# A change to a kernel

A Trainium2 kernel in raw Bass for eight cores. Each change is traced through the code before it is run; then its result is given, and at the end why.

## The inputs

From the reference program:

~~~python
kernel_name = 'mk_prb_d1_jaxref_1024_598236'
def setup_inputs(seed: int = 0):
    np.random.seed(seed)
    _w = jnp.asarray
    def _L0_attn_setup():
        import jax, jax.numpy as jnp
        import numpy as np
        D = 1024
        key = jax.random.key(seed)
        ks = jax.random.split(key, 7)
        s = D ** (-0.5)
        return {'x': jax.random.normal(ks[0], (8, 2048, D), dtype=jnp.float32), 'Wq': jax.random.normal(ks[1], (D, D), dtype=jnp.float32) * s, 'bq': jax.random.normal(ks[2], (D,), dtype=jnp.float32) * 0.01, 'Wk': jax.random.normal(ks[3], (D, D), dtype=jnp.float32) * s, 'bk': jax.random.normal(ks[4], (D,), dtype=jnp.float32) * 0.01, 'Wv': jax.random.normal(ks[5], (D, D), dtype=jnp.float32) * s, 'bv': jax.random.normal(ks[6], (D,), dtype=jnp.float32) * 0.01}
    _L0_attn_in = _L0_attn_setup()
    def _L0_ffn_setup():
        import jax, jax.numpy as jnp
        import numpy as np
        B, S, H, E = (2, 8192, 1024, 8)
        SCALE = 0.5
        key = jax.random.key(seed)
        k1, k2 = jax.random.split(key)
        x = jax.random.normal(k1, (B, S, H), dtype=jnp.float32)
        gate_w = jax.random.normal(k2, (E, H), dtype=jnp.float32) * 0.02
        coeff = SCALE * (1.0 + 0.05 * jnp.arange(E, dtype=jnp.float32))
        expert_w = coeff[:, None, None] * jnp.eye(H, dtype=jnp.float32)
        return {'x': x, 'gate_w': gate_w, 'expert_w': expert_w}
    _L0_ffn_in = _L0_ffn_setup()
    _d = {
        "L0_attn_x": _L0_attn_in["x"],
        "L0_attn_Wq": _L0_attn_in["Wq"],
        "L0_attn_bq": _L0_attn_in["bq"],
        "L0_attn_Wk": _L0_attn_in["Wk"],
        "L0_attn_bk": _L0_attn_in["bk"],
        "L0_attn_Wv": _L0_attn_in["Wv"],
        "L0_attn_bv": _L0_attn_in["bv"],
        "L0_ffn_gate_w": _L0_ffn_in["gate_w"],
        "L0_ffn_expert_w": _L0_ffn_in["expert_w"],
    }
    _x0 = _d["L0_attn_x"]
    _d["L0_attn_x"] = jax.random.normal(jax.random.fold_in(jax.random.key(seed), 1), (8, 4096, 1024), dtype=_x0.dtype)
    del _x0
    return _d
~~~

## The kernel

This version passes the check below. Parts that the changes do not touch are left out, as marked.

~~~python
import contextlib
import numpy as np
import ml_dtypes
import concourse.bass as bass
import concourse.mybir as mybir
from concourse.bass_utils import run_bass_kernel_spmd
F32 = mybir.dt.float32
BF16 = mybir.dt.bfloat16
U32 = mybir.dt.uint32
Act = mybir.ActivationFunctionType
Alu = mybir.AluOpType
AX = mybir.AxisListType.X
D = 1024
NDC = 8
E = 8
C_ONE, C_ZERO, C_EPS = range(3)
CONST_VALS = [1.0, 0.0, 1e-5]
KB = 1024
NXR = 11
NRING = 20
NPR = 6
NV1 = 9
NV2 = 7
LAG = 20
def build_nc(S=4096):
    NT = S // 128
    NW = S // 512
    NQS = S // 256
    HP = NT // 2
    G = HP * NQS
    ND = G // 2
    NCT = NT + E - 1
    NGR = 3 * NCT
    EST = 161
    NPC = 4 * E
    nc = bass.Bass("TRN2", target_bir_lowering=False, dynamic_dma_scratch_size=4096)
    x_h = nc.dram_tensor("x", [S, D], F32, kind="ExternalInput").ap()
    wq_h = nc.dram_tensor("wq", [D, D], F32, kind="ExternalInput").ap()
    wk_h = nc.dram_tensor("wk", [D, D], F32, kind="ExternalInput").ap()
    wvT_h = nc.dram_tensor("wvT", [D, D], F32, kind="ExternalInput").ap()
    ewl_h = nc.dram_tensor("ewl", [E * 2 * 128, 4096], F32, kind="ExternalInput").ap()
    gw_h = nc.dram_tensor("gw", [E, D], F32, kind="ExternalInput").ap()
    bqc_h = nc.dram_tensor("bqc", [128, 8], F32, kind="ExternalInput").ap()
    bkc_h = nc.dram_tensor("bkc", [128, 8], F32, kind="ExternalInput").ap()
    bv_h = nc.dram_tensor("bv", [1, D], F32, kind="ExternalInput").ap()
    cst_h = nc.dram_tensor("cst", [128, 8], F32, kind="ExternalInput").ap()
    i8_h = nc.dram_tensor("i8", [128, 8], F32, kind="ExternalInput").ap()
    idmb_h = nc.dram_tensor("idmb", [128, 128], BF16, kind="ExternalInput").ap()
    rc_h = nc.dram_tensor("rc", [128, 3 * NCT + 129], F32, kind="ExternalInput").ap()
    uo_h = nc.dram_tensor("uo", [128, 256], BF16, kind="ExternalInput").ap()
    out_h = nc.dram_tensor("out", [S + 256, D], F32, kind="ExternalOutput").ap()
    s_QT = nc.dram_tensor("s_QT", [NQS, 128, NDC * 256], BF16, kind="Internal").ap()
    s_V = nc.dram_tensor("s_V", [HP, 128, 2 * D], BF16, kind="Internal").ap()
    s_xnb = nc.dram_tensor("s_xnb", [S, D], BF16, kind="Internal").ap()
    s_w = nc.dram_tensor("s_w", [E * 2 * 128, 4096], BF16, kind="Internal").ap()
    gwrep = [bass.AP(gw_h.tensor, D * e, [[0, 128], [1, D]]) for e in range(E)]
    bvrep = bass.AP(bv_h.tensor, 0, [[0, 128], [1, D]])
    with contextlib.ExitStack() as _es:
        def sb(name, shape, dt):
            return _es.enter_context(nc.sbuf_tensor(name, shape, dt))
        def sem(name):
            return _es.enter_context(nc.semaphore(name))
        def at(name, shape, dt, kb):
            return nc.alloc_sbuf_tensor_at(name, shape, dt, offset=int(kb * KB) - 64)
        consts = sb("consts", [128, 8], F32)
        identb = sb("identb", [128, 128], BF16)
# ... lines 67 to 77 left out
        rstd = sb("rstd", [128, NT], F32)
        lnv = sb("lnv", [128, 4], F32)
        a1 = sb("a1", [128, NT], F32)
        nb = sb("nb", [128, NT], F32)
        bs = sb("bs", [128, 2 * 12], F32)
        gd = sb("gd", [128, NT * E], F32)
        mx = sb("mx", [128, 2], F32)
        linv = sb("linv", [128, 2], F32)
        gmx = sb("gmx", [128, NT], F32)
        KT = at("KT", [128, NDC * S], BF16, 20)
        gwb = at("gwb", [128, 4 * D], F32, 84)
        junk0 = at("junk0", [128, D], BF16, 100)
        junk1 = at("junk1", [128, D], BF16, 102)
        wv_b = at("wv_b", [128, NDC * D], BF16, 104)
        m_sb = at("m_sb", [128, NDC * D], BF16, 120)
        wq_b = at("wq_b", [128, NDC * D], BF16, 136)
        qt_sb = at("qt_sb", [128, 2 * 2 * NDC * 256], BF16, 136)
        wk_b = at("wk_b", [128, NDC * D], BF16, 152)
        xr = [at(f"xr{p}", [128, D], F32, kb) for p, kb in enumerate(
            [192, 196, 200, 168, 172, 220, 176, 180, 184, 188, 216])]
        xnb = [at(f"xnb{p}", [128, D], BF16, kb) for p, kb in enumerate([204, 206, 8, 10])]
        bqr = at("bqr", [128, D], BF16, 12)
        vt = at("vt", [128, 2 * 2 * D], BF16, 208)
        pr = at("pr", [128, NPR * 512], BF16, 104)
        em = at("em", [128, 1024], F32, 110)
        lacc = at("lacc", [128, 1024], F32, 114)
        lfold = at("lfold", [128, 256], F32, 118)
        shift = at("shift", [128, 256], F32, 119)
        vr = [at(f"vr{k}", [128, 2 * D], BF16, kb) for k, kb in enumerate(
            [120, 124, 128, 132, 8, 12, 16, 208, 212])]
        o_sb = at("o_sb", [128, 2 * D], F32, 136)
        bvb = at("bvb", [128, D], F32, 144)
        ring = at("ring", [128, NRING * 512], F32, 152)
        o_last = at("o_last", [128, 2 * D], F32, 152)
        gx = [at("gx0", [128, D], F32, 192), at("gx1", [128, D], F32, 196),
# ... lines 113 to 133 left out
        ld_x = [sem(f"ld_x{p}") for p in range(4)]
        ld_xp = [sem(f"ld_xp{p}") for p in range(NXR)]
        ld_wv = [sem(f"ld_wv{p}") for p in range(NDC)]
        ld_wqk = [sem(f"ld_wqk{p}") for p in range(NDC)]
# ... lines 138 to 146 left out
        ld_q = [sem(f"ld_q{p}") for p in range(2)]
        ld_v = [sem(f"ld_v{p}") for p in range(NV1)]
        ld_gx = [sem(f"ld_gx{p}") for p in range(4)]
        b_st = sem("b_st")
        dv_s = sem("dv_s")
        dv_d = sem("dv_d")
        dv_g = sem("dv_g")
        dv_h = sem("dv_h")
# ... lines 155 to 166 left out
        ac_e = sem("ac_e")
# ... lines 168 to 179 left out
        pe_z = sem("pe_z")
# ... lines 181 to 184 left out
        ac_n = sem("ac_n")
# ... lines 186 to 200 left out
        for j, v in enumerate(CONST_VALS):
            nc.const_aps.register(F32, v, consts[:, j:j + 1])
        def cc(j):
            return consts[:, j:j + 1]
        with contextlib.ExitStack() as _ps:
            pA = _ps.enter_context(nc.psum_tensor("pA", [128, 1024], F32))
            pB = _ps.enter_context(nc.psum_tensor("pB", [128, 1024], F32))
            pS0 = _ps.enter_context(nc.psum_tensor("pS0", [128, 512], F32))
            pS1 = _ps.enter_context(nc.psum_tensor("pS1", [128, 512], F32))
            pM = _ps.enter_context(nc.psum_tensor("pM", [128, 512], F32))
            pL = _ps.enter_context(nc.psum_tensor("pL", [128, 512], F32))
# ... lines 212 to 219 left out
            def m_bank(j):
                b = j if j < 8 else (4, 5, 2, 3, 0, 1)[(j - 8) % 6]
                if b >= 4:
                    return (pS0, pS1, pM, pL)[b - 4][:]
                return pO[b // 2][:, (b % 2) * 512:(b % 2 + 1) * 512]
            def q_bank(w, dt):
                return pO[dt % 2][:, 0:512] if w == NW - 1 else pS[dt % 2][:]
            def kp(g):
                s, h = divmod(g, HP)
                return h if s % 2 == 0 else HP - 1 - h
            v_place, v_count, v_load = [], [], []
            n_loads = [0] * NV1
            for gg in range(G):
                ss, hh = divmod(gg, HP)
                n_pl = NV1 if ss < 8 or (ss == 8 and hh < NV1) else NV2
                v_place.append(kp(gg) % n_pl)
                v_load.append(ss == 0 or hh >= (NV1 if ss <= 8 else NV2))
                n_loads[v_place[gg]] += v_load[gg]
                v_count.append(n_loads[v_place[gg]])
            def group_step(n):
                return EST + (n * 9) // 10
            def groups_at(st):
                return [n for n in range(NGR) if group_step(n) == st]
            def xr_t(i):
                return xr[i % NXR][:]
            dot_seq = ([(i, e) for e in range(4) for i in range(4)]
                       + [(i, e) for i in range(4, NT - 4) for e in range(4)]
                       + [(i, e) for e in range(4) for i in range(NT - 4, NT)])
            def xnb_t(i):
                return xnb[i % 4][:]
            def ring_p(g):
                return ring[:, (g % NRING) * 512:(g % NRING + 1) * 512]
            def ring_d(d):
                r = d % (NRING // 2)
                return ring[:, r * 1024:(r + 1) * 1024]
            def pr_p(j):
                return pr[:, (j % NPR) * 512:(j % NPR + 1) * 512]
            @blk.sync
            def _(sy):
                sy.dma_start(consts[:], cst_h).then_inc(ld_c, 16)
                sy.dma_start(identb[:], idmb_h).then_inc(ld_c, 16)
                def x_load(i):
                    sy.dma_start(xr_t(i), x_h[i * 128:(i + 1) * 128, :]
                                 ).then_inc(ld_x[i], 16)
                def n_store(i):
                    sy.wait_ge(ac_n, i + 1)
                    sy.dma_start(s_xnb[i * 128:(i + 1) * 128, :], xnb_t(i)
                                 ).then_inc(st_n[i % 4], 16)
                def v_store(j):
                    sy.wait_ge(ac_v, 2 * j + 2)
                    sy.dma_start(s_V[j], vt[:, (j % 2) * 2 * D:(j % 2 + 1) * 2 * D]
                                 ).then_inc(st_v[j % 2], 16)
                def q_store(w):
                    sy.wait_ge(ac_q, 8 * w + 8)
                    sy.dma_start(s_QT[2 * w:2 * w + 2].rearrange("b p f -> p b f"),
                                 qt_sb[:, ((w + 1) % 2) * 4096:((w + 1) % 2 + 1) * 4096]
                                 .rearrange("p (b f) -> p b f", b=2)
                                 ).then_inc(st_q[w % 2], 16)
                sy.wait_ge(ld_wqk[5], 32)
                x_load(0)
                x_load(1)
                sy.wait_ge(ld_wqk[7], 32)
                x_load(2)
                x_load(3)
                for i in range(4):
                    n_store(i)
                for i in range(NT):
                    if i + 4 < NT:
                        n_store(i + 4)
                    if i % 2 == 1:
                        v_store(i // 2)
                    if i % 4 == 3 and i >= 7:
                        q_store(i // 4 - 1)
                    if i == 28:
                        sy.wait_ge(dv_d, 22)
                        sy.wait_ge(ac_n, 22)
                        sy.wait_ge(st_q[0], 16)
                        sy.dma_start(qb[0][:], s_QT[0]).then_inc(ld_q[0], 16)
                for p in range(4):
                    sy.wait_ge(st_n[p], 16 * (NT // 4))
                sy.wait_ge(pe_t, NT)
                sy.dma_start(qb[1][:], s_QT[1]).then_inc(ld_q[1], 16)
                q_store(NW - 1)
                sy.wait_ge(pe_q, 8 * NW)
                for p in range(2):
                    sy.wait_ge(st_v[p], 16 * (HP // 2))
                    sy.wait_ge(st_q[p], 16 * (NW // 2))
                for jj in range(G):
                    s, h = divmod(jj, HP)
                    if h == 2 and s + 2 < NQS:
                        sy.wait_ge(pe_s, HP * (s + 1))
                        sy.dma_start(qb[s % 2][:], s_QT[s + 2]).then_inc(ld_q[s % 2], 16)
                    if v_load[jj]:
                        back = NV1 if s < 8 else NV2
                        if jj >= back:
                            sy.wait_ge(pe_p, jj - back + 1)
                        sy.dma_start(vr[v_place[jj]][:], s_V[kp(jj)]
                                     ).then_inc(ld_v[v_place[jj]], 16)
                    if jj == 3:
                        sy.wait_ge(dv_d, 28)
                        sy.wait_ge(ac_n, 28)
                        sy.dma_start(rc[:], rc_h).then_inc(ld_rc, 16)
                        sy.dma_start(uo[:], uo_h).then_inc(ld_rc, 16)
                        sy.dma_start(i8_s[:], i8_h).then_inc(ld_rc, 16)
                        sy.dma_start(bvb[:], bvrep).then_inc(ld_bv, 16)
            @blk.gpsimd
            def _(g):
                for dc in range(NDC):
                    g.dma_start(wq_b[:, dc * D:(dc + 1) * D],
                                wq_h[dc * 128:(dc + 1) * 128, :]).then_inc(ld_wqk[dc], 16)
                    g.dma_start(wk_b[:, dc * D:(dc + 1) * D],
                                wk_h[dc * 128:(dc + 1) * 128, :]).then_inc(ld_wqk[dc], 16)
                    if dc == 0:
                        g.dma_start(bqb[:], bqc_h).then_inc(ld_bq, 16)
                        g.dma_start(bkb[:], bkc_h).then_inc(ld_bq, 16)
                def x_load(i):
                    if i >= NXR:
                        g.wait_ge(dv_d, i - NXR + 1)
                        g.wait_ge(ac_n, i - NXR + 1)
                    g.dma_start(xr_t(i), x_h[i * 128:(i + 1) * 128, :]
                                ).then_inc(ld_xp[i % NXR], 16)
                def g_load(e):
                    if e >= 4:
                        g.wait_ge(dv_k, e - 3)
                    g.dma_start(gwb[:, (e % 4) * D:(e % 4 + 1) * D], gwrep[e]
                                ).then_inc(ld_g[e % 4], 16)
                def wv_load(dc):
                    g.dma_start(wv_b[:, dc * D:(dc + 1) * D],
                                wvT_h[dc * 128:(dc + 1) * 128, :]).then_inc(ld_wv[dc], 16)
# ... lines 349 to 362 left out
                g_load(3)
                for i in range(7, NXR):
                    x_load(i)
                def w_cast(k):
                    r, c = divmod(k, 2)
                    g.dma_start(s_w[r * 128:(r + 1) * 128, c * 2048:(c + 1) * 2048],
                                ewl_h[r * 128:(r + 1) * 128, c * 2048:(c + 1) * 2048]
                                ).then_inc(st_w, 16)
                n_w = 0
                for i in range(NXR, NT):
                    x_load(i)
                    if i % 2 == 1:
                        w_cast(n_w)
                        n_w += 1
                def gx_load(i):
                    if i < 3:
                        g.wait_ge(dv_d, 23 + i)
                        g.wait_ge(ac_n, 23 + i)
                    elif i == 3:
                        g.wait_ge(st_q[0], 16 * (NW // 2))
                    else:
                        g.wait_ge(st_t[i % 4], 16 * (i // 4))
                    g.dma_start(gx[i % 4][:], x_h[i * 128:(i + 1) * 128, :]
                                ).then_inc(ld_gx[i % 4], 16)
                def t_store(i):
                    g.wait_ge(ac_x, i + 1)
                    g.dma_start(out_h[i * 128:(i + 1) * 128, :], gx[i % 4][:]
                                ).then_inc(st_t[i % 4], 16)
                def o_add(s, n_y):
                    for p in range(2):
                        if n_y > p:
                            g.wait_ge(st_y[p], 16 * ((n_y - p + 1) // 2))
                    if s == NQS - 1:
                        for k in range(4):
                            q, h = divmod(k, 2)
                            i = 2 * s + q
                            g.wait_ge(dv_y, 2 * s + k + 1)
                            g.wait_ge(st_t[i % 4], 16 * (i // 4 + 1))
                            g.dma_start(out_h[i * 128:(i + 1) * 128, h * 512:(h + 1) * 512],
                                        o_last[:, k * 512:(k + 1) * 512],
                                        accum_op=Alu.add).then_inc(b_st, 16)
                        return
                    g.wait_ge(dv_y, 2 * s + 2)
                    for q in range(2):
# ... lines 407 to 413 left out
                def x_gather(ct):
                    if ct >= 2:
                        g.wait_ge(pe_x, ct - 1)
                    g.indirect_dma_start(
                        xg[ct % 2][:], None, s_xnb,
                        bass.IndirectOffsetOnAxis(perm_u[:, ct:ct + 1], 0),
                        bounds_check=last, oob_is_err=False).then_inc(ld_xg[ct % 2], 16)
                def w_gather(ct, h):
                    if ct >= 2:
                        g.wait_ge(pe_y, 2 * (ct - 2) + h + 1)
                    g.indirect_dma_start(
                        wx[ct % 2][h][:], None, s_w,
                        bass.IndirectOffsetOnAxis(wi[:, 2 * ct + h:2 * ct + h + 1], 0),
                        bounds_check=last, oob_is_err=False
                    ).then_inc(ld_w[ct % 2][h], 16)
                def y_scatter(ct, n_o):
                    if n_o > 0:
                        g.wait_ge(b_st, 32 * n_o)
                    g.wait_ge(ac_y, 2 * ct + 2)
                    g.indirect_dma_start(
                        out_h, bass.IndirectOffsetOnAxis(perm_u[:, ct:ct + 1], 0),
                        ys[ct % 2][:], None, compute_op=Alu.add).then_inc(st_y[ct % 2], 16)
# ... lines 436 to 467 left out
                for ct in range(NCT):
                    if n_o < NQS and group_step(3 * ct + 2) >= 16 * n_o + 43:
                        o_add(n_o, ct)
                        n_o += 1
# ... lines 472 to 482 left out
            def _(v):
                def stat(i):
                    if i < 4:
                        v.wait_ge(ld_x[i], 16)
                    else:
                        v.wait_ge(ld_xp[i % NXR], 16 * (i // NXR + (i % NXR >= 4)))
                    b = bs[:, (i % 2) * 12:(i % 2 + 1) * 12]
                    v.bn_stats(b[:, 0:6], xr_t(i)[:, 0:512])
                    v.bn_stats(b[:, 6:12], xr_t(i)[:, 512:1024])
                    v.drain()
                    v.bn_aggr(mv[:, 2 * i:2 * i + 2], b).then_inc(dv_s, 1)
                def negm(i):
                    v.wait_ge(ac_r, i // 2 + 1)
                    v.scalar_tensor_tensor(nb[:, i:i + 1], mv[:, 2 * i:2 * i + 1], -1.0,
                                           rstd[:, i:i + 1], op0=Alu.mult,
                                           op1=Alu.mult).then_inc(dv_nb, 1)
                def dot(k, i, e, src):
                    if k % 2 == 0:
                        v.drain()
                    return v.scalar_tensor_tensor(
                        junk[k % 2][:], src, mv[:, 2 * i:2 * i + 1],
                        gwb[:, (e % 4) * D:(e % 4 + 1) * D], op0=Alu.subtract,
                        op1=Alu.mult, accum_out=gd[:, i * E + e:i * E + e + 1])
                def dots(n0, n1):
                    for k in range(n0, n1):
                        i, e = dot_seq[k]
                        if i == 0:
                            v.wait_ge(ld_g[e], 16)
                        o = dot(k, i, e, xr_t(i))
                        if e == 3:
                            o.then_inc(dv_d, 1)
                            if i == NT - 1:
                                v.drain()
                                v.memset(bs[:, 0:1], 0).then_inc(dv_k, 1)
                        elif i == NT - 1:
                            o.then_inc(dv_k, 1)
                v.wait_ge(ld_bq, 32)
                v.tensor_copy(bqr[:].rearrange("p (c k) -> p c k", c=NDC),
                              bqb[:].rearrange("p (c k) -> p c k", k=1)
                              .to_broadcast([128, NDC, 128])).then_inc(dv_br, 1)
                for j in range(3):
                    stat(2 * j)
                    stat(2 * j + 1)
                    negm(2 * j)
                    negm(2 * j + 1)
                dots(0, 4)
                for k in range(NT // 2):
                    if 2 * k + 6 < NT:
                        stat(2 * k + 6)
                        stat(2 * k + 7)
                    dots(8 * k + 4, min(8 * k + 10, 4 * NT))
                    if 2 * k + 6 < NT:
                        negm(2 * k + 6)
                        negm(2 * k + 7)
                    dots(8 * k + 10, min(8 * k + 12, 4 * NT))
                v.drain()
                v.tensor_scalar(a1[:], rstd[:], 1.0, None, op0=Alu.add).then_inc(dv_ab, 1)
                def sub(d):
                    o = ring_v[:, d % (NRING // 2), :, :]
                    v.tensor_tensor(o, o, shift[:].rearrange("p (a q) -> p a q", a=1)
                                    .to_broadcast([128, 4, 256]),
                                    op=Alu.subtract).then_inc(dv_h, 1)
                def laccum(d):
                    v.wait_ge(ac_e, 2 * d + 2)
                    p = pr[:, (d % (NPR // 2)) * 1024:(d % (NPR // 2) + 1) * 1024]
                    v.drain()
                    if d % 8 == 0:
                        v.tensor_copy(lacc[:], p).then_inc(dv_a, 1)
                    else:
                        v.tensor_tensor(lacc[:], lacc[:], p, op=Alu.add).then_inc(dv_a, 1)
                    if d % 8 == 7:
# ... lines 554 to 593 left out
                def vshift(s):
                    v.wait_ge(pe_t2, s + 1)
                    v.tensor_copy(shift[:], pMb[:, 512:768])
                    v.drain()
                def final(s, q):
                    if q == 0:
                        v.wait_ge(pe_l, s + 1)
                        v.reciprocal(linv[:], pM[:, 448:450])
                        v.wait_ge(ac_o, 2 * s + 2)
                        v.wait_ge(ld_bv, 16)
                    v.drain()
                    v.scalar_tensor_tensor(
                        o_sb[:, q * D:(q + 1) * D], o_sb[:, q * D:(q + 1) * D],
                        linv[:, q:q + 1], bvb[:],
                        op0=Alu.mult, op1=Alu.add).then_inc(dv_y, 1)
                def final_last():
                    s = NQS - 1
                    v.wait_ge(pe_l, s + 1)
                    v.reciprocal(linv[:], pM[:, 448:450])
                    v.wait_ge(ac_e, G - 12)
                    v.drain()
                    for k in range(4):
                        q, h = divmod(k, 2)
                        v.wait_ge(pe_z, k + 1)
                        v.scalar_tensor_tensor(
                            o_last[:, k * 512:(k + 1) * 512], pO[q][:, h * 512:(h + 1) * 512],
                            linv[:, q:q + 1], bvb[:, h * 512:(h + 1) * 512],
                            op0=Alu.mult, op1=Alu.add).then_inc(dv_y, 1)
                def bc_t(ap):
                    return ap.rearrange("p (e t) -> p e t", t=1).to_broadcast([128, E, NT])
# ... lines 624 to 750 left out
                def route_e():
                    v.wait_ge(pe_pm, NT)
                    pt = pL[:, NCT:2 * NCT]
                    v.scalar_tensor_tensor(eo, pt, 0.0, padv, op0=Alu.is_equal, op1=Alu.mult)
                    v.tensor_copy(sm, pL[:, 0:NCT])
                    v.drain()
                    v.scalar_tensor_tensor(sm, pt, 128.0, sm, op0=Alu.mult, op1=Alu.add)
                    v.drain()
                    v.scalar_tensor_tensor(perm_u[:], sm, -128.0, eo, op0=Alu.add, op1=Alu.add
                                           ).then_inc(dv_p, 1)
                for dd in range(ND + 24):
# ... lines 762 to 796 left out
                    if dd < ND:
                        vmax(dd)
                    if dd % 8 == 0 and 1 <= dd // 8 <= NQS:
                        vshift(dd // 8 - 1)
            @blk.scalar
            def _(s_):
                s_.wait_ge(ld_c, 32)
                def rs(j):
                    s_.wait_ge(dv_s, 2 * j + 2)
                    k = 2 * (j % 2)
                    s_.activation(lnv[:, k:k + 2],
                                  mv[:, 4 * j:4 * j + 4].rearrange("p (t k) -> p t k", k=2)
                                  [:, :, 1], Act.Ln, bias=cc(C_EPS))
                    s_.drain()
                    s_.activation(rstd[:, 2 * j:2 * j + 2], lnv[:, k:k + 2], Act.Exp,
                                  bias=cc(C_ZERO), scale=-0.5).then_inc(ac_r, 1)
                def xnorm(i):
                    s_.wait_ge(dv_nb, i + 1)
                    if i >= 4:
                        s_.wait_ge(pe_t, i - 3)
                        s_.wait_ge(st_n[i % 4], 16 * (i // 4))
                    s_.activation(xnb_t(i), xr_t(i), Act.Identity, bias=nb[:, i:i + 1],
                                  scale=rstd[:, i:i + 1]).then_inc(ac_n, 1)
                def te(i):
                    s_.wait_ge(pe_t, i + 1)
                    s_.activation(KT_v[:, :, i * 128:(i + 1) * 128],
                                  pT[i % 2].rearrange("p (c s) -> p c s", c=NDC),
                                  Act.Copy).then_inc(ac_t, 1)
                def ve(i):
                    j = i // 2
                    s_.wait_ge(pe_v, i + 1)
                    if i % 2 == 0 and j >= 2:
                        s_.wait_ge(st_v[j % 2], 16 * (j // 2))
                    o = (j % 2) * 2 * D + (i % 2) * D
                    s_.activation(vt[:, o:o + D], pO[i % 2][:], Act.Copy).then_inc(ac_v, 1)
                def me(j):
                    s_.wait_ge(pe_m, j + 1)
                    s_.activation(m_sb[:, j * 512:(j + 1) * 512], m_bank(j),
                                  Act.Copy).then_inc(ac_m, 1)
                def qe(w, dt):
                    s_.wait_ge(pe_q, 8 * w + dt + 1)
                    if dt == 0 and w >= 2:
                        s_.wait_ge(st_q[w % 2], 16 * (w // 2))
                    qv = qt_sb[:].rearrange("p (w b c q) -> p w b c q", w=2, b=2, c=NDC)
                    s_.activation(qv[:, (w + 1) % 2, :, dt, :],
                                  q_bank(w, dt).rearrange("p (b q) -> p b q", b=2),
                                  Act.Identity, bias=bp_sb[:, dt:dt + 1]).then_inc(ac_q, 1)
                for j in range(8):
                    me(j)
                rs(0)
                xnorm(0)
                xnorm(1)
                for j in range(8, 12):
                    me(j)
                te(0)
                te(1)
                rs(1)
                xnorm(2)
                xnorm(3)
                for j in range(12, 16):
                    me(j)
                te(2)
                te(3)
                rs(2)
                for i in range(NT):
# ... lines 862 to 866 left out
                    if i == 2:
                        s_.wait_ge(pe_b, 1)
                        s_.activation(bp_sb[:], pS[0][:, 0:8], Act.Copy)
                        s_.activation(ub[:], pS[1][:, 0:8], Act.Copy)
                        s_.activation(bb[:], pS[1][:, 8:9], Act.Copy).then_inc(ac_b, 1)
                        s_.drain()
                    if i >= 4:
                        qe(i // 4 - 1, 2 * (i % 4))
                        qe(i // 4 - 1, 2 * (i % 4) + 1)
                    if i % 2 == 0 and i + 6 < NT:
                        rs((i + 6) // 2)
                def xn_add(i):
                    s_.wait_ge(dv_g, i + 1)
                    s_.activation(gx[i % 4][:], gx[i % 4][:], Act.Identity,
                                  bias=nb[:, i:i + 1], scale=a1[:, i:i + 1]
                                  ).then_inc(ac_x, 1)
                def copy(gi):
                    s_.wait_ge(pe_s, gi + 1)
                    if gi == 8:
                        s_.wait_ge(dv_d, NT - 5)
                    if gi == 12:
                        s_.wait_ge(dv_d, NT)
                    if gi >= NRING:
                        s_.wait_ge(ac_e, gi - NRING + 1)
                    s_.activation(ring_p(gi), pS[gi % 2][:], Act.Copy).then_inc(ac_c, 1)
                    if gi < NDC:
                        qe(NW - 1, gi)
                def expo(j):
                    s_.wait_ge(dv_h, j // 2 + 1)
                    if j >= NPR:
                        s_.wait_ge(pe_p, j - NPR + 1)
                        s_.wait_ge(dv_a, (j - NPR) // 2 + 1)
                    s_.activation(pr_p(j), ring_p(j), Act.Exp, bias=cc(C_ZERO),
                                  scale=1.0 / 32.0).then_inc(ac_e, 1)
                def o_evict(s):
                    s_.wait_ge(pe_p, HP * (s + 1))
                    if s >= 1:
                        s_.wait_ge(b_st, 32 * s)
                    s_.activation(o_sb[:, 0:D], pA[:], Act.Copy).then_inc(ac_o, 1)
                    s_.activation(o_sb[:, D:2 * D], pB[:], Act.Copy).then_inc(ac_o, 1)
                def g_evict(n):
                    ct, k = divmod(n, 3)
                    if k == 0:
                        s_.wait_ge(pe_x, ct + 1)
                        s_.activation(xgT[:], pLb, Act.Copy).then_inc(ac_xg, 1)
                    else:
                        s_.wait_ge(pe_y, 2 * ct + k)
                        if k == 1 and ct >= 2:
                            s_.wait_ge(st_y[ct % 2], 16 * (ct // 2))
                        s_.activation(ys[ct % 2][:, (k - 1) * 512:k * 512], pL[:],
                                      Act.Copy).then_inc(ac_y, 1)
                s_.wait_ge(dv_ab, 1)
                for dd in range(ND + 24):
                    if dd % 8 == 2 and dd >= 18 and (dd - 18) // 8 < NQS - 1:
                        o_evict((dd - 18) // 8)
                    for n in groups_at(2 * dd - 1):
# ... lines 923 to 931 left out
                    if 0 <= 2 * (dd - 9) < G:
                        expo(2 * (dd - 9))
                    if dd % 2 == 1 and 0 <= (dd - 3) // 2 < NT:
                        xn_add((dd - 3) // 2)
            @blk.tensor
            def _(t_):
                t_.wait_ge(ld_c, 32)
                def tp(i):
                    t_.wait_ge(ac_n, i + 1)
                    if i >= 2:
                        t_.wait_ge(ac_t, i - 1)
                    for dc in range(NDC):
                        tr = t_.transpose(pT[i % 2][:, dc * 128:(dc + 1) * 128],
                                          xnb_t(i)[:, dc * 128:(dc + 1) * 128], identb[:])
                    tr.then_inc(pe_t, 1)
                def vproj(i):
# ... lines 948 to 950 left out
                    for dc in range(NDC):
                        if i == 0:
                            t_.wait_ge(ld_wv[dc], 16)
                        for h in range(2):
                            mm = t_.matmul(pO[i % 2][:, h * 512:(h + 1) * 512],
                                           KT_v[:, dc, i * 128:(i + 1) * 128],
                                           wv_b[:, dc * D + h * 512:dc * D + (h + 1) * 512],
                                           start=(dc == 0), stop=(dc == NDC - 1))
                    mm.then_inc(pe_v, 1)
                def mprod(j, ec):
                    dc, h = divmod(j, 2)
                    return t_.matmul(m_bank(j),
                                     wq_b[:, ec * D + dc * 128:ec * D + (dc + 1) * 128],
                                     wk_b[:, ec * D + h * 512:ec * D + (h + 1) * 512],
                                     start=(ec == 0), stop=(ec == NDC - 1))
                def qproj(w, dt):
                    k = 8 * w + dt
                    if k >= 2:
                        t_.wait_ge(ac_q, k - 1)
                    for dc in range(NDC):
                        mm = t_.matmul(q_bank(w, dt),
                                       m_sb[:, dc * D + dt * 128:dc * D + (dt + 1) * 128],
                                       KT_v[:, dc, w * 512:(w + 1) * 512],
                                       start=(dc == 0), stop=(dc == NDC - 1))
                    mm.then_inc(pe_q, 1)
                for ec in range(NDC):
                    t_.wait_ge(ld_wqk[ec], 32)
                    for j in range(8):
                        mm = mprod(j, ec)
                        if ec == NDC - 1:
                            mm.then_inc(pe_m, 1)
                for j in range(8, 2 * NDC):
                    t_.wait_ge(ac_m, (5, 6, 3, 4, 1, 2, 9, 10)[j - 8])
                    for ec in range(NDC):
                        mm = mprod(j, ec)
                    mm.then_inc(pe_m, 1)
                    if j == 13:
                        t_.wait_ge(ac_m, 8)
# ... lines 989 to 992 left out
                def bias_terms():
# ... lines 994 to 1006 left out
                    for ec in range(NDC):
                        mm = t_.matmul(pS[1][:, 8:9], bqr[:, ec * 128:(ec + 1) * 128],
                                       bkb[:, ec:ec + 1], start=(ec == 0), stop=(ec == NDC - 1))
                    mm.then_inc(pe_b, 1)
                t_.wait_ge(ac_m, 14)
                for i in range(NT):
# ... lines 1013 to 1022 left out
                def cterm(g):
                    for i in range(4 * g, 4 * g + 4):
                        for dc in range(NDC):
                            mm = t_.matmul(pL[:, i:i + 1], KT_v[:, dc, i * 128:(i + 1) * 128],
                                           ub[:, dc:dc + 1], start=(dc == 0),
                                           stop=(dc == NDC - 1))
                    if g == NT // 4 - 1:
                        mm.then_inc(pe_c, 1)
                def scores(gi):
                    s = gi // HP
                    if gi % HP == 0:
                        t_.wait_ge(ld_q[s % 2], 16 * (s // 2 + 1))
                    if gi >= 2:
                        t_.wait_ge(ac_c, gi - 1)
                    else:
                        t_.wait_ge(ac_q, 8 * NW - 8)
                        t_.wait_ge(ac_t, NT)
                    for kk in range(2):
                        k = 2 * kp(gi) + kk
                        for dc in range(NDC):
                            mm = t_.matmul(pS[gi % 2][:, kk * 256:(kk + 1) * 256],
                                           KT_v[:, dc, k * 128:(k + 1) * 128],
                                           qb[s % 2][:, dc * 256:(dc + 1) * 256],
                                           start=(dc == 0), stop=(dc == NDC - 1))
                    mm.then_inc(pe_s, 1)
                def pv(j):
                    if j == 0:
                        t_.wait_ge(ac_q, 8 * NW)
                    t_.wait_ge(ld_v[v_place[j]], 16 * v_count[j])
                    t_.wait_ge(ac_e, j + 1)
                    p = pr_p(j)
                    if j == G - 1:
                        for k in range(4):
                            q, h = divmod(k, 2)
                            for kk in range(2):
                                o = kk * D + h * 512
                                mm = t_.matmul(
                                    pO[q][:, h * 512:(h + 1) * 512],
                                    p[:, kk * 256 + q * 128:kk * 256 + (q + 1) * 128],
                                    vr[v_place[j]][:, o:o + 512], start=False, stop=(kk == 1))
                            mm.then_inc(pe_z, 1)
                        return
                    for kk in range(2):
                        for q in range(2):
                            if j % HP == 0 and j > 0 and kk == 0:
                                t_.wait_ge(ac_o, 2 * (j // HP) - 1 + q)
                            for h in range(2):
                                o = kk * D + h * 512
                                mm = t_.matmul(
                                    pO[q][:, h * 512:(h + 1) * 512],
                                    p[:, kk * 256 + q * 128:kk * 256 + (q + 1) * 128],
                                    vr[v_place[j]][:, o:o + 512],
                                    start=(j % HP == 0 and kk == 0),
                                    stop=(j % HP == HP - 1 and kk == 1))
                    mm.then_inc(pe_p, 1)
                def lsum(s):
                    t_.wait_ge(dv_l, s + 1)
                    for q in range(2):
                        mm = t_.matmul(pM[:, 448 + q:449 + q], lfold[:, q * 128:(q + 1) * 128],
                                       cc(C_ONE), start=True, stop=True)
                    mm.then_inc(pe_l, 1)
                def rowmax_t(s):
                    t_.wait_ge(dv_f, s + 1)
                    for q in range(2):
                        tr = t_.transpose(pMb[:, q * 128:(q + 1) * 128],
                                          e2[:, q * 128:(q + 1) * 128], identb[:])
                    tr.then_inc(pe_t1, 1)
                def shift_t(s):
                    t_.wait_ge(dv_m, s + 1)
                    for q in range(2):
                        tr = t_.transpose(pMb[:, 512 + q * 128:512 + (q + 1) * 128],
                                          mbc[:, q * 128:(q + 1) * 128], identb[:])
                    tr.then_inc(pe_t2, 1)
                def count():
                    t_.wait_ge(dv_oh, 1)
                    t_.wait_ge(dv_c, 1)
                    t_.matmul(pL[:, 0:256], uo[:, 0:128], oh[:], start=True, stop=True)
                    mm = t_.matmul(pL[:, 256:512], uo[:, 128:256], oh[:], start=True, stop=True)
                    mm.then_inc(pe_r, 1)
                def invert(t):
                    t_.wait_ge(dv_ra, t + 1)
                    k = t % 8
                    t_.matmul(pL[:, 0:2 * NCT], rsel[:, k * 128:(k + 1) * 128],
                              asel[:, 2 * NCT * k:2 * NCT * (k + 1)],
                              start=(t == 0), stop=(t == NT - 1)).then_inc(pe_pm, 1)
                def group(n):
                    ct, k = divmod(n, 3)
                    if k == 0:
                        t_.wait_ge(ld_xg[ct % 2], 16 * (ct // 2 + 1))
                        if ct >= 1:
                            t_.wait_ge(ac_y, 2 * ct)
                        else:
                            t_.wait_ge(dv_p, 1)
                        for dc in range(NDC):
# ... lines 1117 to 1119 left out
                        tr.then_inc(pe_x, 1)
                        return
                    h = k - 1
                    t_.wait_ge(ld_w[ct % 2][h], 16 * (ct // 2 + 1))
# ... lines 1124 to 1126 left out
                    def product(n_dc):
                        for dc in range(n_dc):
                            mm = t_.matmul(pL[:], xgT[:, dc * 128:(dc + 1) * 128],
                                           wx[ct % 2][h][:, dc * 512:(dc + 1) * 512],
                                           start=(dc == 0), stop=(dc == n_dc - 1))
                        mm.then_inc(pe_y, 1)
                    if ct < NT:
                        product(NDC)
                        return
                    with t_.If_lt(used, ct + 1):
                        product(1)
# ... lines 1138 to 1140 left out
                for gi in range(G + LAG + 4):
                    if gi == EST:
                        t_.wait_ge(dv_sl, 1)
                        t_.reg_load(used, n_ct[0:1, 0:1])
                    if gi < G:
                        scores(gi)
                    step_groups = groups_at(gi)
                    if len(step_groups) == 2:
                        group(step_groups[0])
                        step_groups = step_groups[1:]
                    if gi < NDC:
                        if gi == 0:
                            t_.wait_ge(ac_v, NT)
                        qproj(NW - 1, gi)
                    if HP - NT // 4 <= gi < HP:
                        cterm(gi - HP + NT // 4)
                    if gi >= 39 and (gi - 39) % HP == 0 and gi < G + 16:
                        lsum((gi - 39) // HP)
                    if gi == G - 1 + LAG:
                        lsum(NQS - 1)
                    if 0 <= gi - LAG < G:
                        pv(gi - LAG)
                    if gi >= HP and gi % HP == 0 and gi // HP <= NQS:
                        rowmax_t(gi // HP - 1)
                    if gi >= HP and gi % HP == 1 and gi // HP <= NQS:
                        shift_t(gi // HP - 1)
                    if gi == 4 * NT + 1:
                        count()
                    if 140 <= gi < 156 and gi % 2 == 0:
                        for t in range(4):
                            invert(2 * (gi - 140) + t)
                    for n in step_groups:
                        group(n)
    return nc
def _host_inputs(inputs, S=4096):
    f32 = np.float32
# ... lines 1177 to 1208 left out
    }
    return shared
_NC_CACHE = {}
def kernel(L0_attn_x, L0_attn_Wq, L0_attn_bq, L0_attn_Wk, L0_attn_bk,
           L0_attn_Wv, L0_attn_bv, L0_ffn_gate_w, L0_ffn_expert_w):
    S = 4096
# ... lines 1215 to 1232 left out
~~~

## The check

Each version is built for the chip and then run in the instruction-level simulator with its race detector on. The run must end, and the outputs must be finite and agree with the reference within bounds. A version can fail by a data race, a semaphore race, a deadlock, NaN or inf, wrong values, a read of memory that it has not written, or a refusal by the build. The simulator fills memory that was never written with NaN and refuses most reads of bytes that still belong to an earlier tile.

## Change 1, to the kernel above

~~~diff
--- before.py
+++ after.py
@@ -526,15 +526,20 @@
                     negm(2 * j)
                     negm(2 * j + 1)
                 dots(0, 4)
+                n_d = 4
                 for k in range(NT // 2):
+                    n = 3 if k < 2 else 8
                     if 2 * k + 6 < NT:
                         stat(2 * k + 6)
                         stat(2 * k + 7)
-                    dots(8 * k + 4, min(8 * k + 10, 4 * NT))
+                    else:
+                        n = 4 * NT - n_d if k == NT // 2 - 1 else n
+                    dots(n_d, n_d + n * 3 // 4)
                     if 2 * k + 6 < NT:
                         negm(2 * k + 6)
                         negm(2 * k + 7)
-                    dots(8 * k + 10, min(8 * k + 12, 4 * NT))
+                    dots(n_d + n * 3 // 4, n_d + n)
+                    n_d += n
                 v.drain()
                 v.tensor_scalar(a1[:], rstd[:], 1.0, None, op0=Alu.add).then_inc(dv_ab, 1)
                 def sub(d):
@@ -1051,17 +1056,6 @@
                     t_.wait_ge(ld_v[v_place[j]], 16 * v_count[j])
                     t_.wait_ge(ac_e, j + 1)
                     p = pr_p(j)
-                    if j == G - 1:
-                        for k in range(4):
-                            q, h = divmod(k, 2)
-                            for kk in range(2):
-                                o = kk * D + h * 512
-                                mm = t_.matmul(
-                                    pO[q][:, h * 512:(h + 1) * 512],
-                                    p[:, kk * 256 + q * 128:kk * 256 + (q + 1) * 128],
-                                    vr[v_place[j]][:, o:o + 512], start=False, stop=(kk == 1))
-                            mm.then_inc(pe_z, 1)
-                        return
                     for kk in range(2):
                         for q in range(2):
                             if j % HP == 0 and j > 0 and kk == 0:
@@ -1075,6 +1069,23 @@
                                     start=(j % HP == 0 and kk == 0),
                                     stop=(j % HP == HP - 1 and kk == 1))
                     mm.then_inc(pe_p, 1)
+                def pv_last():
+                    for j in range(G - 4, G):
+                        t_.wait_ge(ld_v[v_place[j]], 16 * v_count[j])
+                    t_.wait_ge(ac_e, G)
+                    for q in range(2):
+                        for j in range(G - 4, G):
+                            p = pr_p(j)
+                            for h in range(2):
+                                for kk in range(2):
+                                    o = kk * D + h * 512
+                                    mm = t_.matmul(
+                                        pO[q][:, h * 512:(h + 1) * 512],
+                                        p[:, kk * 256 + q * 128:kk * 256 + (q + 1) * 128],
+                                        vr[v_place[j]][:, o:o + 512], start=False,
+                                        stop=(j == G - 1 and kk == 1))
+                                if j == G - 1:
+                                    mm.then_inc(pe_z, 1)
                 def lsum(s):
                     t_.wait_ge(dv_l, s + 1)
                     for q in range(2):
@@ -1156,9 +1167,10 @@
                         cterm(gi - HP + NT // 4)
                     if gi >= 39 and (gi - 39) % HP == 0 and gi < G + 16:
                         lsum((gi - 39) // HP)
-                    if gi == G - 1 + LAG:
+                    if gi == G - 4 + LAG:
                         lsum(NQS - 1)
-                    if 0 <= gi - LAG < G:
+                        pv_last()
+                    if 0 <= gi - LAG < G - 4:
                         pv(gi - LAG)
                     if gi >= HP and gi % HP == 0 and gi // HP <= NQS:
                         rowmax_t(gi // HP - 1)
~~~

### Trace

1. The hunks in order, with S=4096: NT=32, HP=16, NQS=16, G=256, NXR=11.
- Hunk 1 changes the split of `dots(...)` over the k loop on the Vector queue. It touches `gd`, `junk`, reads of `xr` and `gwb`, and the timing of `dv_d` and `dv_k`.
- Hunk 2 removes the special last case of `pv`, with its `pe_z` increments.
- Hunk 3 adds `pv_last()`, which covers j=252..255 at once. It touches `pO[0]`, `pO[1]`, `pr`, `vr`, `ld_v`, `ac_e` and `pe_z`.
- Hunk 4 moves `lsum(NQS - 1)` from step 275 to step 272, calls `pv_last()` there, and limits `pv` to j<252.

2. Hunk 1, coverage of indices. `n_d = 4` after `dots(0, 4)`. At k=0, n=3 gives dots(4,6) and dots(6,7), because 3*3//4=2. At k=1, n=3 gives dots(7,9) and dots(9,10). For k=2..14, n=8 each: k=2 gives dots(10,16) and dots(16,18), and after k=14 n_d=10+104=114. At k=15, 2k+6=36 is not below 32, so n=128-114=14, giving dots(114,124) and dots(124,128). Every index 0..127 is issued once, so the results in `gd` are complete if the queue reaches them.

3. Hunk 1, when `dv_d` rises. `dot_seq` begins with `[(i, e) for e in range(4) for i in range(4)]`. Indices 0..3 are e=0, 4..7 are e=1, 8..11 are e=2 and 12..15 are e=3. The increment stands under `if e == 3: o.then_inc(dv_d, 1)`. So the first `dv_d` increment belongs to index 12 (tile 0, e=3). In the old code, indices 0..19 were issued before k=2, which allowed `dv_d` to reach 5: four from tiles 0..3 and one from tile 4 at index 19. In the new code, only 0..9 are issued before k=2, so `dv_d` is 0 there.

4. Does anything before index 12 in the Vector order need `dv_d`? The body of k runs `stat(2 * k + 6)` and `stat(2 * k + 7)` before its dots.
- k=0: stat(6), stat(7). These tiles are in the first 11 loads, whose `x_load` skips the waits under `if i >= NXR`.
- k=1: stat(8), stat(9). Both are below 11, with `ld_xp[8]` and `ld_xp[9]` target 16*(0+1)=16. This closes.
- k=2: stat(10), stat(11). Tile 10 is loaded by `for i in range(7, NXR)`. Tile 11 is the first tile with i>=NXR.

5. Tile 11 followed through. stat(11) executes `v.wait_ge(ld_xp[i % NXR], 16 * (i // NXR + (i % NXR >= 4)))`. With i=11 this is `ld_xp[0]` >= 16*(1+0)=16. Tile 0 was loaded by the Sync queue into `ld_x[0]`, so it supplies nothing to `ld_xp[0]`. The printed source is the GpSimd `x_load(11)`, called first in `for i in range(NXR, NT)`. That call begins with `g.wait_ge(dv_d, i - NXR + 1)`, which is `dv_d` >= 1, since it overwrites the slot `xr[0]` that tile 0 occupies.

6. Could `dv_d` reach 1 without stat(11)? Its increments come from `dots` on the Vector queue. The one for tile 0 is index 12, issued in k=2's `dots(10, 16)`, which stands after stat(11) in the same instruction stream. The Trainium skill describes one instruction stream per engine and a strict FIFO queue for VectorE, so index 12 cannot pass the blocked wait. The printed code before that point contains no other `dv_d` increment. Lines 349 to 362 sit in GpSimd's early loads, before `g_load(3)`, and `x_load(11)` is plainly in the later loop.

7. The cycle is therefore: Vector waits in stat(11) for `ld_xp[0]` at 16; GpSimd waits in `x_load(11)` for `dv_d` at 1; `dv_d` waits for Vector index 12, which lies behind stat(11). No timing changes it. For comparison, under the old split stat(11) found index 12 already issued, as its 0..19 came earlier, so the load had a way to proceed. The other engines then stop too: `xnorm` for tile 11 needs `dv_nb` 12, which needs negm(11) after the same stat.

8. Remaining places: counts of `pe_p`. `pv` now increments `pe_p` for j=0..251, so it reaches 252. The V load for jj=255 waits for 255-7+1=249. `expo(255)` waits for 255-6+1=250. The last `o_evict`, s=14, waits for 240. All are at most 252, so the lost increments starve no printed wait.

9. Order of `pv_last` at step 272. pv(251) was issued at step 271. `lsum(15)` waits for `dv_l` 16, behind sums that need `ac_e` 256. `expo(255)` needs `pe_p` 250, issued by step 269, and `dv_a` (255-6)//2+1=125. The groups that Scalar evicts meanwhile end at step 161+(116*9)//10=265, before 272. No new cycle shows here.

10. Buffers in `pv_last`. `pr_p` for j=252..255 uses slots 0,1,2,3 of 6, all distinct. In strip s=15, kp=15-h gives 3,2,1,0 for h=12..15, so the `vr` places with NV2=7 are 3,2,1,0, also distinct. The four `ld_v` waits use `v_count` for the matching places. `start=False` continues the sums opened at j=240, and the sum over four j and two kk per half is complete. `pe_z` still rises four times in the order q,h: at q=0 h=0, h=1, then q=1 h=0, h=1, which matches `divmod(k, 2)` in `final_last`. Reads of `pO[0]` by Vector overlap PE work on `pO[1]`, which is a different set of banks. This part closes.

11. `o_last` overlays ring slots 0..3 (8 KiB at 152). Those slots last hold g=240..243, and `final_last` waits `ac_e` G-12=244, which covers expo 243. The earlier `lsum` does not disturb this.

12. Weighing: hunks 2 to 4 hold up on the printed lines. Hunk 1 reduces the dots issued before k=2 to ten, below the index 12 that releases the reuse of `xr[0]`, and stat(11) then waits on a load that waits on it. This occurs on every schedule and early, long before the attention tail runs. The forecast is a hang, found when the simulator stops with Vector and GpSimd both waiting.

Verdict before the run: it deadlocks (chance of passing: 2 in 100).

### Result

The version deadlocked.

~~~text
DeadlockException: Deadlock detected!
simulate(): machine quiescent with 5 timeline(s) still parked — deadlock:
  Core 0: DVE waits for PL, PL waits for DVE.
  The program has branches, so an instruction said to be still to come may never run.
  Core 0: DVE is stuck at I-1413 (EventSemaphore, just before kernel.py:490): ld_xp0 (Sem105) is 0 and must be >= 16. PL I-585 (DMACopy, kernel.py:339) would add 16, but comes 2 instructions after I-583, where PL is stuck; 1 more instruction would add to it.
  Core 0: PL is stuck at I-583 (EventSemaphore, just before kernel.py:339): dv_d (Sem166) is 0 and must be >= 1. DVE I-1423 (TensorScalarPtr, kernel.py:502) would add 1, but comes 10 instructions after I-1413, where DVE is stuck; 31 more instructions would add to it.
  Core 0: PE is stuck at I-6629 (EventSemaphore, just before kernel.py:949): ac_n (Sem202) is 9 and must be >= 10. ACT I-3573 (Activation, kernel.py:823) would add 1, but comes 7 instructions after I-3566, where ACT is stuck; 22 more instructions would add to it.
  Core 0: ACT is stuck at I-3566 (EventSemaphore, just before kernel.py:812): dv_s (Sem165) is 11 and must be >= 12. DVE I-1417 (BNStatsAggregate, kernel.py:493) would add 1, but comes 4 instructions after I-1413, where DVE is stuck; 20 more instructions would add to it.
  Core 0: SP is stuck at I-144 (EventSemaphore, just before kernel.py:266): ac_n (Sem202) is 9 and must be >= 10. ACT I-3573 (Activation, kernel.py:823) would add 1, but comes 7 instructions after I-3566, where ACT is stuck; 22 more instructions would add to it.
~~~

## Trying a fix

Step 7 found this fault. DVE stands in `stat(11)` with `ld_xp0` at 0 of 16, and PL in `x_load(11)` with `dv_d` at 0 of 1. `n = 3 if k < 2 else 8` issues only ten dots; the repair tried here issues index 12 before `stat(11)`.

~~~diff
--- before.py
+++ after.py
@@ -529,5 +529,5 @@
                 n_d = 4
                 for k in range(NT // 2):
-                    n = 3 if k < 2 else 8
+                    n = 5 if k < 2 else 8
                     if 2 * k + 6 < NT:
                         stat(2 * k + 6)
~~~

Fourteen dots now precede `k = 2`, so `dv_d` reaches 2. Later, `stat(2 * k + 7)` needs `n_d` at least 15 at `k = 3` and 8k-12 from `k = 4`; it is 8k-2. The last pass takes 118 to 127. Index 12 now follows `negm(9)`, which the failed run passed with `dv_d` at 0. The remaining risk is a fault in the untried `pv_last` or in left-out lines. Chance of passing: 89 in 100.

The patched version passed the check.

The pass confirms that two more dots in each of the first two passes let `stat(11)` get its tile. It tests `pv_last` and the moved `lsum` only together with this patch, and the patched version was not run on a chip. The patch cures the fault and adds no wait. It gives up part of the delay: fourteen dots precede `k = 2`, against ten in the change and twenty before it. No other printed place needs mending.

## Why change 1 failed

The deciding rule is in the code: a wait must not stand, on its own in-order queue, ahead of the work that would release it. The Trainium skill gives VectorE a strict FIFO queue and lists unsatisfiable waits as a hang cause, so a chip would hang too. Before the change, the first twenty dots, which include Vector's last use of tile 0 in `xr[0]`, were issued ahead of the first stat whose tile reuses a slot.

The trace in hindsight. Steps 3, 5 and 6 decided it, and they hold. Step 7's remark on `xnorm` for tile 11 is true, but ACT parks earlier, at `dv_s` 11 of 12, with `ac_n` at 9. Step 6 passed over left-out lines 349 to 362 only as early loads, and the message's two counts bear it out: two instructions still to come add to `ld_xp0`, as tiles 11 and 22 need, and 32 add to `dv_d`, one for each tile.

The failing run never reached what steps 8 to 11 trace, `pv_last` and `lsum`. The patched version changes no line that they cite and passed with those hunks in place, which agrees with their reading that no fault lies there.

To carry over. When a change delays work that releases a buffer slot, count the releases issued before each later wait on that same in-order queue for a load that needs them, above all at the first reuse of the slot ring.
